# A change to a kernel

A Trainium2 kernel in raw Bass. Each change is traced through the code before it is run; then its result is given, and at the end why.

## The inputs

From the reference program:

~~~python
kernel_name = 'mk_flamingo_gated_d1_seqx_r8_2e7cfa'
~~~

The reference program's inputs, by name, type and shape:

~~~text
x: float32 [32, 128, 128]
ctx_1024: float32 [32, 120, 128]
fside_1xSxS2_0: float32 [1, 128, 120]
g_xattn: float32 [1]
g_ffn: float32 [1]
L0_xattn_W1: float32 [128, 128]
L0_xattn_b1: float32 [128]
L0_xattn_W2: float32 [128, 128]
L0_xattn_b2: float32 [128]
L0_ffn_w1: float32 [512, 128]
L0_ffn_b1: float32 [512]
L0_ffn_w2: float32 [128, 512]
L0_ffn_b2: float32 [128]
~~~

## The kernel

This version passes the check below. Lines that stand in the diff are not repeated here, as marked.

~~~python
# ... lines 1 to 3 stand in the diff
ALU = mybir.AluOpType
ACT = mybir.ActivationFunctionType
# ... lines 6 to 16 stand in the diff
XQ_ON_POOL = [4, 4, 4, 4, 4, 4, 4, 2, 2]
RELU_ON_ACT = [3, 3, 4, 3, 4, 3, 3, 4, 3]
RESULT_ON_DVE = [1, 1, 1, 1, 1, 1, 1, 1, 1]
# ... lines 20 to 31 stand in the diff
    def before(self, g):
        return sum(self[:g])
def flamingo_gated_block(nc, x, ctx_kT, ctx_v, attn_par, mlp_par, mask, g_attn, g_ffn, fb2, out):
    P = x.shape[0]
    D = ctx_kT.shape[0]
    K = mask.shape[1]
    B = x.shape[1] // D
    G = len(TILES)
    START = [sum(TILES[:g]) for g in range(G + 1)]
    TG = max(TILES)
    LOAD = 2 * TG
    C = mlp_par.shape[1] // (P + D)
    N = TG * D
    SM_SCALE = float(D) ** -0.5
    XN_POOL, XQ_POOL = Share(XN_ON_POOL), Share(XQ_ON_POOL)
    XN_DVE, XQ_DVE = (Share(t - n for t, n in zip(TILES, part)) for part in (XN_ON_POOL, XQ_ON_POOL))
    RELU_ACT = [Share(int(c < n) for n in RELU_ON_ACT) for c in range(C)]
    RELU_DVE = [Share(int(c >= n) for n in RELU_ON_ACT) for c in range(C)]
# ... lines 50 to 56 stand in the diff
        def pb(name, shape, dt=F32):
            return es.enter_context(nc.psum_tensor(name, shape, dt))
        def sem(name):
            return es.enter_context(nc.semaphore(name))
        x_sb = sb("x_sb", [P, B * D])
        kT_sb = sb("kT_sb", [D, B * K])
        v_sb = sb("v_sb", [K, B * D])
        y_sb = sb("y_sb", [P, B * D])
        mask_sb = sb("mask_sb", [P, K])
        mask_neg = sb("mask_neg", [P, K])
        ap_sb = sb("ap_sb", list(attn_par.shape))
        mp_sb = sb("mp_sb", list(mlp_par.shape))
        W2T_sb, W1_sb = ap_sb[:, 0:D], ap_sb[:, D:2 * D]
# ... lines 70 to 83 stand in the diff
        bc_wide = sb("bc_wide", [D, P])
        M = sb("M", [D, D])
        M_sum = sb("M_sum", [D, 1])
        wv = sb("wv", [D, 1])
        bb = sb("bb", [P, 1])
        u, u_D = sb("u", [D, 1]), sb("u_D", [D, 1])
        Mk = sb("Mk", [D, D])
        wk_0, wk_neg = sb("wk_0", [D, 1]), sb("wk_neg", [D, 1])
# ... lines 92 to 98 stand in the diff
            return [sb(f"{name}_{i}", shape, dt) for i in range(2)]
        st1, mv1 = pair("st1", [P, TG, 6]), pair("mv1", [P, TG, 2])
        ve1, nm1, rs1 = pair("ve1", [P, TG]), pair("nm1", [P, TG]), pair("rs1", [P, TG])
        xn = pair("xn", [P, N])
        xaT = pair("xaT", [D, N])
        kpT = pair("kpT", [D, TG * K])
        sc = pair("sc", [P, TG, K])
        mn = pair("mn", [P, TG])
        pr = pair("pr", [P, TG, K])
        den, rec = pair("den", [P, TG]), pair("rec", [P, TG])
        prT = pair("prT", [K, N])
# ... lines 110 to 119 stand in the diff
        bank_O = pb("bank_O", [P, N])
        bank_H = [pb(f"bank_H{c}", [P, N]) for c in range(C)]
        xqT_ps = bank_H[0][:, 0:N // 2].bitcast(BF16)
        x_in = [sem(f"x_in{g}") for g in range(G)]
        kT_in = [sem(f"kT_in{i}") for i in range(B // LOAD)]
        v_in = [sem(f"v_in{i}") for i in range(B // LOAD)]
        ap_in, mp_in, fb2_in, gate_in, mask_in, y_out = (
# ... lines 127 to 133 stand in the diff
        xT_out, kp_out, exp_done, pT_out, xqT_out, y_act = (
            sem(n) for n in ("xT_out", "kp_out", "exp_done", "pT_out", "xqT_out", "y_act"))
# ... lines 136 to 145 stand in the diff
            if RELU_ACT[c][g]:
                engine.wait_ge(h_act[c], RELU_ACT[c].before(g + 1))
            else:
# ... lines 149 to 154 stand in the diff
            return slice((START[g] + j) * n, (START[g] + j + 1) * n)
        def cols(g, n=D):
            return slice(0, TILES[g] * n)
        def schedule(once={}, **stages):
            steps = [(DUE[name], name, once[name], ()) for name in once]
            for name, stage in stages.items():
                run, share = stage if isinstance(stage, tuple) else (stage, [1] * G)
                steps += [(DUE[name] + GROUP_DUE[g], name, run, (g,)) for g in range(G) if share[g]]
            for _, _, step, group in sorted(steps, key=lambda s: s[:2]):
                step(*group)
        block = es.enter_context(nc.Block())
        @block.sync
        def _(sp):
            def load_x(g):
                sp.dma_start(x_sb[:, of(g)], x[:, of(g)]).then_inc(x_in[g], 16)
            def load_ctx(i):
                ks, vs = slice(i * LOAD * K, (i + 1) * LOAD * K), slice(i * LOAD * D, (i + 1) * LOAD * D)
                sp.dma_start(kT_sb[:, ks], ctx_kT[:, ks]).then_inc(kT_in[i], 16)
                sp.dma_start(v_sb[:, vs], ctx_v[:, vs]).then_inc(v_in[i], 16)
            for g in range(G):
                load_x(g)
                if g == 2:
                    sp.dma_start(mp_sb[:, :], mlp_par).then_inc(mp_in, 16)
                elif g % 2 == 1 and g // 2 < B // LOAD:
                    load_ctx(g // 2)
            for g in range(G):
                if Y_DVE[g]:
                    sp.wait_ge(y_dve, Y_DVE.before(g + 1))
                else:
                    sp.wait_ge(y_pool, Y_ACT.before(g + 1))
                sp.dma_start(out[:, of(g)], y_sb[:, of(g)]).then_inc(y_out, 16)
            sp.wait_ge(y_out, 16 * G)
        @block.gpsimd
        def _(pool):
            nc.gpsimd.memset(zeros_h[:, :], 0.0).then_inc(zeros_up, 1)
            nc.gpsimd.memset(half[:, :], -0.5).then_inc(consts, 1)
            nc.gpsimd.memset(ident[:, :], 0.0).then_inc(consts, 1)
            pool.wait_ge(consts, 2)
            nc.gpsimd.affine_select(out=ident[:, :], in_=ident[:, :], compare_op=ALU.not_equal, fill=1.0,
# ... lines 194 to 199 stand in the diff
                i, t = g % 2, cols(g, 1)
                pool.wait_ge(mv1_done, START[g + 1])
                if g >= 2:
                    if XN_POOL.before(g - 1):
                        pool.wait_ge(xn_pool, XN_POOL.before(g - 1))
                    if XN_DVE.before(g - 1):
                        pool.wait_ge(xn_dve, XN_DVE.before(g - 1))
                nc.gpsimd.tensor_scalar(ve1[i][:, t], mv1[i][:, t, 1], EPS, 1.0, ALU.add, ALU.mult).then_inc(ve1_done, 1)
                nc.gpsimd.tensor_scalar(nm1[i][:, t], mv1[i][:, t, 0], -1.0, 0.0, ALU.mult, ALU.add).then_inc(ve1_done, 1)
                pool.wait_ge(ve1_done, 2 * g + 2)
                nc.gpsimd.tensor_tensor(rs1[i][:, t], ve1[i][:, t], half[:, t], ALU.pow).then_inc(rs1_done, 1)
            def normalise_pool(g):
                i = g % 2
                pool.wait_ge(rs1_done, g + 1)
                if g >= 2:
                    pool.wait_ge(xT_ready, g - 1)
                for j in range(XN_POOL[g]):
                    nc.gpsimd.tensor_scalar(xn[i][:, tile(j)], x_sb[:, of(g, j)], nm1[i][:, j:j + 1],
                                            rs1[i][:, j:j + 1], ALU.add, ALU.mult).then_inc(xn_pool, 1)
            def rstd2(g):
                i, t = g % 2, cols(g, 1)
                pool.wait_ge(mv2_done, START[g + 1])
                if g >= 2:
                    if XQ_POOL.before(g - 1):
                        pool.wait_ge(xq_pool, XQ_POOL.before(g - 1))
                    if XQ_DVE.before(g - 1):
                        pool.wait_ge(xq_dve, XQ_DVE.before(g - 1))
                nc.gpsimd.tensor_scalar(ve2[i][:, t], mv2[i][:, t, 1], EPS, ACT_SCALE ** -2, ALU.add,
                                        ALU.mult).then_inc(ve2_done, 1)
                nc.gpsimd.tensor_scalar(nm2[i][:, t], mv2[i][:, t, 0], -1.0, 0.0, ALU.mult, ALU.add).then_inc(ve2_done, 1)
                pool.wait_ge(ve2_done, 2 * g + 2)
# ... lines 231 to 241 stand in the diff
                nc.gpsimd.tensor_tensor(y_sb[:, of(g)], y_sb[:, of(g)], x_sb[:, of(g)], ALU.add).then_inc(y_pool, 1)
            schedule(rstd1=rstd1, rstd2=rstd2, add_residual=(add_residual, Y_ACT), normalise_pool=(normalise_pool, XN_POOL),
                     quantise_pool=(quantise_pool, XQ_POOL))
        @block.tensor
        def _(pe):
            def keep_warm(n):
                for _ in range(n):
                    nc.tensor.matmul(bank_A[0:P // 2, 0:P // 2], zeros_h[:, :], zeros_h[:, :], start=True, stop=True)
            pe.wait_ge(zeros_up, 1)
            keep_warm(50)
            last_in_T = [None]
            def fold_mm1():
                pe.wait_ge(ap_in, 16)
                nc.tensor.matmul(bank_H[0][:, 0:D], W2T_sb, W1_sb, start=True, stop=True)
                nc.tensor.matmul(bank_H[1][:, 0:1], W2T_sb, b1_sb, start=True, stop=True).then_inc(fold_mm, 1)
            def fold_mm2():
                pe.wait_ge(fold_cp, 3)
                nc.tensor.matmul(bank_H[2][:, 0:D], Wc[:, :], Wc[:, :], start=True, stop=True)
                nc.tensor.matmul(bank_H[3][:, 0:1], Wc[:, :], bc[:, :], start=True, stop=True)
                nc.tensor.matmul(bank_O[:, 0:1], bc_wide[:, :], bc[:, :], start=True, stop=True).then_inc(fold_mm, 1)
            def fold_mm3():
                pe.wait_ge(fold_cp, WV_UP)
                nc.tensor.matmul(bank_H[0][:, 0:1], ones[:, :], wv[:, :], start=True, stop=True).then_inc(fold_mm, 1)
            def transpose_x(g):
                if g == 0:
                    pe.wait_ge(ident_up, 1)
                if last_in_T[0]:
                    pe.wait_ge(*last_in_T[0])
                last_in_T[0] = (xT_out, g + 1)
                for j in range(TILES[g]):
                    if j < XN_POOL[g]:
                        pe.wait_ge(xn_pool, XN_POOL.before(g) + j + 1)
                    else:
                        pe.wait_ge(xn_dve, XN_DVE.before(g) + j - XN_POOL[g] + 1)
                    mm = nc.tensor.transpose(bank_T[:, tile(j)], xn[g % 2][:, tile(j)], ident[:, :])
                mm.then_inc(xT_ready, 1)
            def project_keys(g):
                if g == 0:
                    pe.wait_ge(fold_cp, MK_UP)
                pe.wait_ge(kT_in[(START[g + 1] - 1) // LOAD], 16)
                if last_in_T[0]:
                    pe.wait_ge(*last_in_T[0])
                last_in_T[0] = (kp_out, g + 1)
                nc.tensor.matmul(bank_T[:, cols(g, K)], Mk[:, :], kT_sb[:, of(g, n=K)],
                                 start=True, stop=True).then_inc(kp_ready, 1)
            def scores(g):
                pe.wait_ge(xT_out, g + 1)
                pe.wait_ge(kp_out, g + 1)
                if g:
                    pe.wait_ge(masked, START[g])
                for j in range(TILES[g]):
                    mm = nc.tensor.matmul(bank_S[:, j * K:(j + 1) * K], xaT[g % 2][:, tile(j)],
                                          kpT[g % 2][:, j * K:(j + 1) * K], start=True, stop=True)
                mm.then_inc(s_ready, 1)
            def transpose_probs(g):
                if g:
                    pe.wait_ge(x2_done, START[g])
                for j in range(TILES[g]):
                    pe.wait_ge(exp_done, START[g] + j + 1)
                    mm = nc.tensor.transpose(bank_A[0:K, tile(j)], pr[g % 2][:, j, :], ident[:, :])
                mm.then_inc(pT_ready, 1)
            def attend(g):
                pe.wait_ge(pT_out, g + 1)
                pe.wait_ge(v_in[(START[g + 1] - 1) // LOAD], 16)
                for j in range(TILES[g]):
                    mm = nc.tensor.matmul(bank_A[:, tile(j)], prT[g % 2][:, tile(j)], v_sb[:, of(g, j)],
# ... lines 308 to 350 stand in the diff
                     hidden=hidden, mlp_out=mlp_out)
        @block.scalar
        def _(act):
            act.dma_start(ap_sb[:, :], attn_par).then_inc(ap_in, 16)
            act.dma_start(mask_sb[:, :], mask).then_inc(mask_in, 16)
            act.dma_start(gates[:, 0:1], g_attn.partition_broadcast(P)).then_inc(gate_in, 16)
            act.dma_start(gates[:, 1:2], g_ffn.partition_broadcast(P)).then_inc(gate_in, 16)
            act.dma_start(fb2_sb[:, :], fb2).then_inc(fb2_in, 16)
            act.wait_ge(gate_in, 32)
            nc.scalar.activation(tg[:, :], gates[:, :], ACT.Tanh).then_inc(gated, 1)
            act.wait_ge(gated, 1)
            nc.scalar.mul(tg_out[:, :], tg[:, 1:2], 1.0 / (ACT_SCALE * W_SCALE)).then_inc(tg_out_up, 1)
            act.wait_ge(ident_up, 1)
# ... lines 364 to 372 stand in the diff
                    act.wait_ge(s_ready, g - 1)
                nc.scalar.add(xaT[g % 2][:, cols(g)], bank_T[:, cols(g)], 1.0).then_inc(xT_out, 1)
            def copy_keys(g):
                if g == 0:
                    act.wait_ge(fold_cp, FOLDS)
                act.wait_ge(kp_ready, g + 1)
                if g >= 2:
                    act.wait_ge(s_ready, g - 1)
                nc.scalar.activation(kpT[g % 2][:, cols(g, K)], bank_T[:, cols(g, K)], ACT.Identity,
                                     scale=-1.0, bias=wk_neg[:, :]).then_inc(kp_out, 1)
            def exponentials(g):
                i = g % 2
                if g >= 2:
                    act.wait_ge(pT_ready, g - 1)
                    act.wait_ge(rec_done, g - 1)
                for j in range(TILES[g]):
                    act.wait_ge(masked, START[g] + j + 1)
                    nc.scalar.activation(pr[i][:, j, :], sc[i][:, j, :], ACT.Exp, scale=-1.0, bias=mn[i][:, j:j + 1],
                                         accum_out=den[i][:, j:j + 1]).then_inc(exp_done, 1)
            def copy_probsT(g):
                act.wait_ge(pT_ready, g + 1)
                if g >= 2:
                    act.wait_ge(pv_ready, g - 1)
                nc.scalar.activation(prT[g % 2][:, cols(g)], bank_A[0:K, cols(g)], ACT.Copy, scale=tg[0:K, 0:1]).then_inc(pT_out, 1)
            def copy_xqT(g):
# ... lines 398 to 413 stand in the diff
                nc.scalar.activation(y_sb[:, of(g)], bank_O[:, cols(g)], ACT.Copy, scale=tg_out[:, 0:1]).then_inc(y_act, 1)
            schedule(once=dict(scale_weights=scale_weights), scale_mlp=(scale_mlp, Y_ACT),
                     copy_xT=copy_xT, copy_keys=copy_keys, exponentials=exponentials, copy_probsT=copy_probsT,
# ... lines 417 to 422 stand in the diff
                for j in range(TILES[g]):
                    dve.wait_ge(st_done, START[g] + j + 1)
                    nc.vector.bn_aggr(mv[g % 2][:, j, :], st[g % 2][:, j, :]).then_inc(mv_done, 1)
            def stats1(g):
                dve.wait_ge(x_in[g], 16)
                if g >= 2:
                    dve.wait_ge(ve1_done, 2 * (g - 1))
                    if XN_DVE.before(g - 1):
                        dve.wait_ge(xn_dve, XN_DVE.before(g - 1))
                layer_stats(g, st1, mv1, st1_done, mv1_done)
            def normalise_dve(g):
                i = g % 2
                dve.wait_ge(rs1_done, g + 1)
                if g >= 2:
                    dve.wait_ge(xT_ready, g - 1)
                for j in range(XN_POOL[g], TILES[g]):
                    nc.vector.tensor_scalar(xn[i][:, tile(j)], x_sb[:, of(g, j)], mv1[i][:, j, 0:1],
                                            rs1[i][:, j:j + 1], ALU.subtract, ALU.mult).then_inc(xn_dve, 1)
            def fold_cp1():
                dve.wait_ge(fold_mm, 1)
                nc.vector.tensor_copy(Wc[:, :], bank_H[0][:, 0:D]).then_inc(fold_cp, 1)
                nc.vector.tensor_tensor(bc[:, :], bank_H[1][:, 0:1], b2_sb, ALU.add).then_inc(fold_cp, 1)
                dve.wait_ge(consts, CONSTS)
                dve.wait_ge(fold_cp, 2)
                nc.vector.tensor_scalar(bc_wide[:, :], ones[:, :], bc[:, 0:1], None, ALU.mult).then_inc(fold_cp, 1)
            def fold_cp2():
                dve.wait_ge(fold_mm, 2)
                nc.vector.tensor_scalar(wv[:, :], bank_H[3][:, 0:1], SM_SCALE, None, ALU.mult).then_inc(fold_cp, 1)
                nc.vector.tensor_scalar(M[:, :], bank_H[2][:, 0:D], SM_SCALE, 0.0, ALU.mult, ALU.add,
                                        accum_out=M_sum[:, :]).then_inc(fold_cp, 1)
                nc.vector.tensor_scalar(bb[:, :], bank_O[:, 0:1], SM_SCALE / D, None, ALU.mult).then_inc(fold_cp, 1)
                dve.wait_ge(fold_cp, 5)
                nc.vector.tensor_tensor(u[:, :], wv[:, :], M_sum[:, :], ALU.subtract).then_inc(fold_cp, 1)
                dve.wait_ge(fold_cp, 7)
                nc.vector.tensor_scalar(u_D[:, :], u[:, :], 1.0 / D, None, ALU.mult).then_inc(fold_cp, 1)
                dve.wait_ge(fold_cp, 8)
                nc.vector.tensor_scalar(Mk[:, :], M[:, :], u_D[:, 0:1], None, ALU.add).then_inc(fold_cp, 1)
            def fold_cp3():
                dve.wait_ge(fold_mm, 3)
                nc.vector.scalar_tensor_tensor(out=wk_0[:, :], in0=bank_H[0][:, 0:1], scalar=1.0 / D, in1=bb[:, :],
# ... lines 463 to 475 stand in the diff
                    dve.wait_ge(mask_up, 1)
                if g >= 2:
                    dve.wait_ge(exp_done, START[g - 1])
                dve.wait_ge(s_ready, g + 1)
                for j in range(TILES[g]):
                    nc.vector.tensor_tensor_reduce(sc[i][:, j, :], bank_S[:, j * K:(j + 1) * K], mask_neg[:, :],
                                                   1.0, HIGHEST, ALU.add, ALU.min, mn[i][:, j:j + 1]).then_inc(masked, 1)
            def reciprocals(g):
                dve.wait_ge(exp_done, START[g + 1])
                if g >= 2:
                    dve.wait_ge(x2_done, START[g - 1])
                nc.vector.reciprocal(rec[g % 2][:, cols(g, 1)], den[g % 2][:, cols(g, 1)]).then_inc(rec_done, 1)
            def residual(g):
                i = g % 2
                dve.wait_ge(rec_done, g + 1)
                dve.wait_ge(pv_ready, g + 1)
                for j in range(TILES[g]):
                    nc.vector.scalar_tensor_tensor(out=x_sb[:, of(g, j)], in0=bank_A[:, tile(j)],
                                                   scalar=rec[i][:, j:j + 1], in1=x_sb[:, of(g, j)],
                                                   op0=ALU.mult, op1=ALU.add).then_inc(x2_done, 1)
            def stats2(g):
                dve.wait_ge(x2_done, START[g + 1])
                if g >= 2:
                    dve.wait_ge(ve2_done, 2 * (g - 1))
                    if XQ_DVE.before(g - 1):
                        dve.wait_ge(xq_dve, XQ_DVE.before(g - 1))
                layer_stats(g, st2, mv2, st2_done, mv2_done)
# ... lines 503 to 539 stand in the diff
                    dve.wait_ge(tg_out_up, 1)
# ... lines 541 to 550 stand in the diff
    import concourse.bacc as bacc
    from concourse.bass_utils import run_bass_kernel_spmd
    a = {k: np.asarray(v) for k, v in inputs.items()}
    Bn, S, D = a["x"].shape
    S2 = a["ctx_1024"].shape[1]
    HID = a["L0_ffn_w1"].shape[0]
    P, C = 128, HID // 128
    c = np.ascontiguousarray
    arrays = {
        "x": c(a["x"].transpose(1, 0, 2).reshape(S, Bn * D)),
        "ctx_kT": c(a["ctx_1024"].transpose(2, 0, 1).reshape(D, Bn * S2)),
        "ctx_v": c(a["ctx_1024"].transpose(1, 0, 2).reshape(S2, Bn * D)),
        "attn_par": np.concatenate([a["L0_xattn_W2"].T, a["L0_xattn_W1"], a["L0_xattn_b1"].reshape(D, 1),
                                    a["L0_xattn_b2"].reshape(D, 1)], axis=1),
        "mlp_par": np.concatenate([a["L0_ffn_w1"].T,
                                   a["L0_ffn_w2"].T.reshape(C, P, D).transpose(1, 0, 2).reshape(P, C * D),
                                   a["L0_ffn_b1"].reshape(C, P).T], axis=1),
        "mask": c(a["fside_1xSxS2_0"].reshape(S, S2)),
        "g_attn": c(a["g_xattn"]),
        "g_ffn": c(a["g_ffn"]),
        "fb2": c(a["L0_ffn_b2"].reshape(1, D)),
    }
    nc = bacc.Bacc("TRN2", target_bir_lowering=False, num_devices=1)
    args = [nc.dram_tensor(f"in_{n}", v.shape, mybir.dt.from_np(v.dtype), kind="ExternalInput").ap()
            for n, v in arrays.items()]
    out = nc.dram_tensor("out_y", (S, Bn * D), F32, kind="ExternalOutput").ap()
    flamingo_gated_block(nc, *args, out)
    r = run_bass_kernel_spmd(nc, [{f"in_{n}": v for n, v in arrays.items()}], core_ids=[0])
    y = r.results[0]["out_y"]
    return c(y.reshape(S, Bn, D).transpose(1, 0, 2))
~~~

## The check

Each version is built for the chip and then run in the instruction-level simulator with its race detector on. The run must end, and the outputs must be finite and agree with the reference within bounds. A version can fail by a data race, a semaphore race, a deadlock, NaN or inf, wrong values, a read of memory that it has not written, or a refusal by the build. The simulator fills memory that was never written with NaN and refuses most reads of bytes that still belong to an earlier tile.

## Change 1, to the kernel above

~~~diff
--- before.py
+++ after.py
@@ -1,3 +1,4 @@
+import struct
 from contextlib import ExitStack
 import concourse.bass as bass
 from concourse import mybir
@@ -6,11 +7,14 @@
 F32 = mybir.dt.float32
 BF16 = mybir.dt.bfloat16
 I16 = mybir.dt.int16
+I8 = mybir.dt.int8
 EPS = 1e-5
 ACT_SCALE = 16.0
 W_SCALE = 64.0
 HIGHEST = 3.4028234663852886e38
-LO, HI = -128.0, 127.0
+BYTE_BASE = 128.0
+BYTE_BITS = 0x4300
+BYTE_PAIR = struct.unpack("<f", struct.pack("<HH", BYTE_BITS, BYTE_BITS))[0]
 GROUP_DUE = [0, 479, 973, 1479, 1977, 2457, 2988, 3461, 4000]
 TILES = [4, 4, 4, 4, 4, 4, 4, 2, 2]
 XN_ON_POOL = [3, 4, 2, 3, 4, 3, 3, 1, 2]
@@ -20,12 +24,12 @@
 DUE = dict(
     quantise_dve=0, stats1=452, fold_cp1=550, rstd1=1184, normalise_dve=1227, fold_cp2=1271,
     fold_cp3=1294, normalise_pool=1422, copy_xT=1576, keep_warm0=1782, fold_mm1=1803, copy_keys=1831,
-    keep_warm2=1832, fold_mm2=1946, row_maxima=2121, scale_weights=2267, clip_weights=2420,
+    keep_warm2=1832, fold_mm2=1946, row_maxima=2121, scale_weights=2267, widen_weights=2420, split_base=2975, fold_base=3020,
     exponentials=2438, transpose_x=2531, keep_warm5=2532, copy_probsT=2725, reciprocals=2736,
     keep_warm1=2813, fold_mm3=2818, project_keys=2850, keep_warm4=2871, residual=2976, stats2=3001,
-    keep_warm3=3005, scores=3049, scale_mlp=3283, clip_xq=3531, rstd2=3651, quantise_pool=3671,
+    keep_warm3=3005, scores=3049, scale_mlp=3283, rstd2=3651, quantise_pool=3671,
     add_residual=3672, transpose_probs=3683, copy_xqT=3877, attend=3951, hidden_sums3=4014, relu0=4158,
-    relu1=4165, clip_h0=4200, relu3=4219, relu2=4292, clip_h1=4478, result=4735, transpose_xq=4916,
+    relu1=4165, relu3=4219, relu2=4292, result=4735, transpose_xq=4916,
     hidden_sums2=4920, hidden=5146, mlp_out=5878,
 )
 class Share(list):
@@ -50,7 +54,7 @@
     Y_DVE, Y_ACT = Share(int(v) for v in RESULT_ON_DVE), Share(int(not v) for v in RESULT_ON_DVE)
     WARMERS = 6
     WV_UP, MK_UP, FOLDS = 4, 9, 11
-    CONSTS, QUANTS = 4, 4
+    CONSTS, QUANTS = 5, 4
     with ExitStack() as es:
         def sb(name, shape, dt=F32):
             return es.enter_context(nc.sbuf_tensor(name, shape, dt))
@@ -70,14 +74,20 @@
         b1_sb, b2_sb = ap_sb[:, 2 * D:2 * D + 1], ap_sb[:, 2 * D + 1:2 * D + 2]
         gates = sb("gates", [P, 2])
         tg = sb("tg", [P, 2])
-        mp_16 = sb("mp_16", list(mlp_par.shape), I16)
-        w_q = sb("w_q", [P, C * (P + D)], BF16)
-        w1_q, w2_q = w_q[:, 0:C * P], w_q[:, C * P:C * (P + D)]
+        mp_8 = sb("mp_8", list(mlp_par.shape), I8)
+        w1_q = sb("w1_q", [P, C * P], BF16)
+        w2_q = sb("w2_q", [P, C * D], BF16)
         fb1_q = sb("fb1_q", [P, C])
-        fb1_8 = sb("fb1_8", [P, C])
         fb2_sb = sb("fb2_sb", [1, D])
-        fb2_16 = sb("fb2_16", [1, D], I16)
+        fb2_8 = sb("fb2_8", [1, D], I8)
         fb2_q = sb("fb2_q", [1, D], BF16)
+        corr = sb("corr", [3 * 32, D])
+        corr_hi = sb("corr_hi", [3 * 32, D], BF16)
+        corr_r1 = sb("corr_r1", [3 * 32, D])
+        corr_mid = sb("corr_mid", [3 * 32, D], BF16)
+        corr_h = sb("corr_h", [3 * 32, D], BF16)
+        less_base = sb("less_base", [P, 3 * 32], BF16)
+        pick_h = sb("pick_h", [3 * 32, P], BF16)
         tg_out = sb("tg_out", [P, 1])
         Wc = sb("Wc", [D, D])
         bc = sb("bc", [D, 1])
@@ -92,7 +102,7 @@
         ident = sb("ident", [P, P])
         ident_h = sb("ident_h", [P, P], BF16)
         ones = sb("ones", [P, P])
-        sixteen_h = sb("sixteen_h", [1, P], BF16)
+        sixteen_h = sb("sixteen_h", [1, 3 * 32], BF16)
         zeros_h = sb("zeros_h", [P, P // 2], BF16)
         half = sb("half", [P, TG])
         def pair(name, shape, dt=F32):
@@ -110,10 +120,10 @@
         st2, mv2 = pair("st2", [P, TG, 6]), pair("mv2", [P, TG, 2])
         ve2, nm2, rs2 = pair("ve2", [P, TG]), pair("nm2", [P, TG]), pair("rs2", [P, TG])
         xq16 = pair("xq16", [P, N], I16)
-        xq = pair("xq", [P, N], BF16)
         xqT = pair("xqT", [D, N], BF16)
-        h16 = pair("h16", [P, C, N], I16)
-        hq = pair("hq", [P, C, N], BF16)
+        h16 = pair("h16", [P, C * N], I16)
+        def low_byte(t, cols):
+            return t[:, cols].bitcast(I8)[:, 0::2]
         bank_T = pb("bank_T", [P, 512])
         bank_S = pb("bank_S", [P, TG * K])
         bank_A = pb("bank_A", [P, N])
@@ -127,7 +137,8 @@
             sem(n) for n in ("ap_in", "mp_in", "fb2_in", "gate_in", "mask_in", "y_out"))
         zeros_up, consts, ident_up, ident_h_up, gated, tg_out_up, mask_up = (
             sem(n) for n in ("zeros_up", "consts", "ident_up", "ident_h_up", "gated", "tg_out_up", "mask_up"))
-        fold_mm, fold_cp, quant16, quantd = (sem(n) for n in ("fold_mm", "fold_cp", "quant16", "quantd"))
+        fold_mm, fold_cp, quant8, quantd = (sem(n) for n in ("fold_mm", "fold_cp", "quant8", "quantd"))
+        bytes_up, pick_up, corr_mm, corr_cp = (sem(n) for n in ("bytes_up", "pick_up", "corr_mm", "corr_cp"))
         xT_ready, kp_ready, s_ready, pT_ready, pv_ready, xqT_ready, h_ready, o_ready = (
             sem(n) for n in ("xT_ready", "kp_ready", "s_ready", "pT_ready", "pv_ready", "xqT_ready", "h_ready",
                              "o_ready"))
@@ -136,10 +147,8 @@
         h_act = [sem(f"h_act{c}") for c in range(C)]
         st1_done, mv1_done, xn_dve, masked, rec_done, x2_done = (
             sem(n) for n in ("st1_done", "mv1_done", "xn_dve", "masked", "rec_done", "x2_done"))
-        st2_done, mv2_done, xq_dve, xq_done, y_dve = (
-            sem(n) for n in ("st2_done", "mv2_done", "xq_dve", "xq_done", "y_dve"))
+        st2_done, mv2_done, xq_dve, y_dve = (sem(n) for n in ("st2_done", "mv2_done", "xq_dve", "y_dve"))
         h_dve = [sem(f"h_dve{c}") for c in range(C)]
-        hq_done = [sem(f"hq_done{k}") for k in range(C // 2)]
         ve1_done, rs1_done, xn_pool, ve2_done, rs2_done, xq_pool, y_pool = (
             sem(n) for n in ("ve1_done", "rs1_done", "xn_pool", "ve2_done", "rs2_done", "xq_pool", "y_pool"))
         def wait_chunk(engine, c, g):
@@ -149,6 +158,8 @@
                 engine.wait_ge(h_dve[c], RELU_DVE[c].before(g + 1))
         def tile(j):
             return slice(j * D, (j + 1) * D)
+        def hcols(c, g):
+            return slice(c * N, c * N + TILES[g] * D)
         def of(g, j=None, n=D):
             if j is None:
                 return slice(START[g] * n, START[g + 1] * n)
@@ -194,6 +205,7 @@
                                     base=0, pattern=[[-1, P]], channel_multiplier=1).then_inc(ident_up, 1)
             nc.gpsimd.memset(ones[:, :], 1.0).then_inc(consts, 1)
             nc.gpsimd.memset(sixteen_h[:, :], 16.0).then_inc(consts, 1)
+            nc.gpsimd.memset(less_base[:, :], -BYTE_BASE).then_inc(consts, 1)
             pool.wait_ge(mask_in, 16)
             nc.gpsimd.tensor_scalar(mask_neg[:, :], mask_sb[:, :], -1.0, 0.0, ALU.mult, ALU.add).then_inc(mask_up, 1)
             def rstd1(g):
@@ -231,11 +243,13 @@
                 nc.gpsimd.tensor_tensor(rs2[i][:, t], ve2[i][:, t], half[:, t], ALU.pow).then_inc(rs2_done, 1)
             def quantise_pool(g):
                 i = g % 2
+                if g == 0:
+                    pool.wait_ge(bytes_up, 4)
                 pool.wait_ge(rs2_done, g + 1)
                 if g >= 2:
-                    pool.wait_ge(xq_done, g - 1)
+                    pool.wait_ge(xqT_ready, g - 1)
                 for j in range(XQ_POOL[g]):
-                    nc.gpsimd.tensor_scalar(xq16[i][:, tile(j)], x_sb[:, of(g, j)], nm2[i][:, j:j + 1],
+                    nc.gpsimd.tensor_scalar(low_byte(xq16[i], tile(j)), x_sb[:, of(g, j)], nm2[i][:, j:j + 1],
                                             rs2[i][:, j:j + 1], ALU.add, ALU.mult).then_inc(xq_pool, 1)
             def add_residual(g):
                 pool.wait_ge(y_act, Y_ACT.before(g + 1))
@@ -308,43 +322,53 @@
                                           start=True, stop=True)
                 mm.then_inc(pv_ready, 1)
             def transpose_xq(g):
-                pe.wait_ge(xq_done, g + 1)
+                if XQ_POOL[g]:
+                    pe.wait_ge(xq_pool, XQ_POOL.before(g + 1))
+                if XQ_DVE[g]:
+                    pe.wait_ge(xq_dve, XQ_DVE.before(g + 1))
                 if g == 0:
                     pe.wait_ge(ident_h_up, 1)
                     pe.wait_ge(fold_cp, FOLDS)
                 else:
                     wait_chunk(pe, 0, g - 1)
                 for j in range(TILES[g]):
-                    mm = nc.tensor.transpose(xqT_ps[:, tile(j)], xq[g % 2][:, tile(j)], ident_h[:, :])
+                    mm = nc.tensor.transpose(xqT_ps[:, tile(j)], xq16[g % 2][:, tile(j)].bitcast(BF16), ident_h[:, :])
                 mm.then_inc(xqT_ready, 1)
             def hidden(g):
                 pe.wait_ge(xqT_out, g + 1)
                 for c in range(C):
                     if g == 0 and c == 0:
-                        pe.wait_ge(quantd, 1)
+                        pe.wait_ge(quantd, QUANTS)
                     elif g and c:
                         wait_chunk(pe, c, g - 1)
                     nc.tensor.matmul(bank_H[c][:, cols(g)], w1_q[:, c * P:(c + 1) * P], xqT[g % 2][:, cols(g)],
                                      start=True, stop=True).then_inc(h_ready, 1)
+            def fold_base():
+                pe.wait_ge(fold_cp, FOLDS)
+                pe.wait_ge(consts, CONSTS)
+                pe.wait_ge(quantd, QUANTS)
+                for c in range(C):
+                    nc.tensor.matmul(bank_O[0:96, 0:D], less_base[:, :], w2_q[:, c * D:(c + 1) * D], start=(c == 0), stop=False)
+                nc.tensor.matmul(bank_O[0:96, 0:D], sixteen_h[:, :], fb2_q[:, :], start=False, stop=True).then_inc(corr_mm, 1)
             def mlp_out(g):
                 if g == 0:
-                    pe.wait_ge(quantd, QUANTS)
-                    pe.wait_ge(consts, CONSTS)
+                    pe.wait_ge(pick_up, 4)
+                    pe.wait_ge(corr_cp, 7)
                 elif Y_DVE[g - 1]:
                     pe.wait_ge(y_dve, Y_DVE.before(g))
                 else:
                     pe.wait_ge(y_act, Y_ACT.before(g))
                 for j in range(TILES[g]):
-                    nc.tensor.matmul(bank_O[:, tile(j)], sixteen_h[:, :], fb2_q[:, :], start=(j == 0), stop=False)
+                    nc.tensor.matmul(bank_O[:, tile(j)], pick_h[:, :], corr_h[:, :], start=(j == 0), stop=False)
                 for c in range(C):
-                    if c % 2 == 0:
-                        pe.wait_ge(hq_done[c // 2], g + 1)
+                    wait_chunk(pe, c, g)
                     for j in range(TILES[g]):
-                        mm = nc.tensor.matmul(bank_O[:, tile(j)], hq[g % 2][:, c, tile(j)],
+                        at = slice(c * N + j * D, c * N + (j + 1) * D)
+                        mm = nc.tensor.matmul(bank_O[:, tile(j)], h16[g % 2][:, at].bitcast(BF16),
                                               w2_q[:, c * D:(c + 1) * D], start=False,
                                               stop=(j == TILES[g] - 1 and c == C - 1))
                 mm.then_inc(o_ready, 1)
-            schedule(once=dict(fold_mm1=fold_mm1, fold_mm2=fold_mm2, fold_mm3=fold_mm3,
+            schedule(once=dict(fold_mm1=fold_mm1, fold_mm2=fold_mm2, fold_mm3=fold_mm3, fold_base=fold_base,
                                **{f"keep_warm{w}": lambda: keep_warm(16) for w in range(WARMERS)}),
                      transpose_x=transpose_x, project_keys=project_keys, scores=scores,
                      transpose_probs=transpose_probs, attend=attend, transpose_xq=transpose_xq,
@@ -364,9 +388,9 @@
             nc.scalar.copy(ident_h[:, :], ident[:, :]).then_inc(ident_h_up, 1)
             def scale_weights():
                 act.wait_ge(mp_in, 16)
-                nc.scalar.activation(mp_16[:, :], mp_sb[:, :], ACT.Copy, scale=W_SCALE).then_inc(quant16, 1)
+                nc.scalar.activation(mp_8[:, :], mp_sb[:, :], ACT.Copy, scale=W_SCALE).then_inc(quant8, 1)
                 act.wait_ge(fb2_in, 16)
-                nc.scalar.activation(fb2_16[:, :], fb2_sb[:, :], ACT.Copy, scale=W_SCALE).then_inc(quant16, 1)
+                nc.scalar.activation(fb2_8[:, :], fb2_sb[:, :], ACT.Copy, scale=W_SCALE).then_inc(quant8, 1)
             def copy_xT(g):
                 act.wait_ge(xT_ready, g + 1)
                 if g >= 2:
@@ -398,16 +422,17 @@
                 act.wait_ge(xqT_ready, g + 1)
                 if g >= 2:
                     act.wait_ge(h_ready, C * (g - 1))
-                nc.scalar.copy(xqT[g % 2][:, cols(g)], xqT_ps[:, cols(g)]).then_inc(xqT_out, 1)
+                nc.scalar.copy(xqT[g % 2][:, cols(g)], low_byte(xqT_ps, cols(g))).then_inc(xqT_out, 1)
             def relu(c):
                 def stage(g):
                     if g == 0 and c == 0:
                         act.wait_ge(quantd, QUANTS)
+                        act.wait_ge(bytes_up, 4)
                     act.wait_ge(h_ready, C * g + c + 1)
                     if g >= 2:
-                        act.wait_ge(hq_done[c // 2], g - 1)
-                    nc.scalar.activation(h16[g % 2][:, c, cols(g)], bank_H[c][:, cols(g)], ACT.Relu, bias=fb1_q[:, c:c + 1],
-                                         scale=1.0 / W_SCALE).then_inc(h_act[c], 1)
+                        act.wait_ge(o_ready, g - 1)
+                    nc.scalar.activation(low_byte(h16[g % 2], hcols(c, g)), bank_H[c][:, cols(g)], ACT.Relu,
+                                         bias=fb1_q[:, c:c + 1]).then_inc(h_act[c], 1)
                 return stage
             def scale_mlp(g):
                 act.wait_ge(o_ready, g + 1)
@@ -417,6 +442,12 @@
                      copy_xqT=copy_xqT, **{f"relu{c}": (relu(c), RELU_ACT[c]) for c in range(C)})
         @block.vector
         def _(dve):
+            for t in xq16 + h16:
+                nc.vector.memset(t[:, :].bitcast(F32), BYTE_PAIR).then_inc(bytes_up, 1)
+            nc.vector.memset(pick_h[:, :], 0.0).then_inc(pick_up, 1)
+            dve.wait_ge(pick_up, 1)
+            for p in range(3):
+                nc.vector.memset(pick_h[32 * p:32 * p + 1, :], 1.0).then_inc(pick_up, 1)
             def layer_stats(g, st, mv, st_done, mv_done):
                 for j in range(TILES[g]):
                     nc.vector.bn_stats(st[g % 2][:, j, :], x_sb[:, of(g, j)]).then_inc(st_done, 1)
@@ -463,13 +494,27 @@
                                                op0=ALU.mult, op1=ALU.subtract).then_inc(fold_cp, 1)
                 dve.wait_ge(fold_cp, 10)
                 nc.vector.tensor_tensor(wk_neg[:, :], wk_0[:, :], wv[:, :], ALU.subtract).then_inc(fold_cp, 1)
-            def clip_weights():
-                dve.wait_ge(quant16, 2)
-                nc.vector.tensor_scalar(w_q[:, :], mp_16[:, 0:C * (P + D)], HI, LO, ALU.min, ALU.max).then_inc(quantd, 1)
-                nc.vector.tensor_scalar(fb1_8[:, :], mp_16[:, C * (P + D):], HI, LO, ALU.min, ALU.max).then_inc(quantd, 1)
-                nc.vector.tensor_scalar(fb2_q[:, :], fb2_16[:, :], HI, LO, ALU.min, ALU.max).then_inc(quantd, 1)
-                dve.wait_ge(quantd, 2)
-                nc.vector.tensor_scalar(fb1_q[:, :], fb1_8[:, :], ACT_SCALE / W_SCALE, None, ALU.mult).then_inc(quantd, 1)
+            def widen_weights():
+                dve.wait_ge(quant8, 2)
+                nc.vector.tensor_scalar(w1_q[:, :], mp_8[:, 0:C * P], 1.0 / W_SCALE, None, ALU.mult).then_inc(quantd, 1)
+                nc.vector.tensor_copy(w2_q[:, :], mp_8[:, C * P:C * (P + D)]).then_inc(quantd, 1)
+                nc.vector.tensor_scalar(fb1_q[:, :], mp_8[:, C * (P + D):], ACT_SCALE / W_SCALE, None,
+                                        ALU.mult).then_inc(quantd, 1)
+                nc.vector.tensor_copy(fb2_q[:, :], fb2_8[:, :]).then_inc(quantd, 1)
+            def split_base():
+                dve.wait_ge(corr_mm, 1)
+                nc.vector.tensor_copy(corr[:, :], bank_O[0:96, 0:D]).then_inc(corr_cp, 1)
+                dve.wait_ge(corr_cp, 1)
+                nc.vector.tensor_copy(corr_hi[:, :], corr[:, :]).then_inc(corr_cp, 1)
+                dve.wait_ge(corr_cp, 2)
+                nc.vector.tensor_tensor(corr_r1[:, :], corr[:, :], corr_hi[:, :], ALU.subtract).then_inc(corr_cp, 1)
+                dve.wait_ge(corr_cp, 3)
+                nc.vector.tensor_copy(corr_mid[:, :], corr_r1[:, :]).then_inc(corr_cp, 1)
+                dve.wait_ge(corr_cp, 4)
+                nc.vector.tensor_copy(corr_h[0:32, :], corr_hi[0:32, :]).then_inc(corr_cp, 1)
+                nc.vector.tensor_copy(corr_h[32:64, :], corr_mid[32:64, :]).then_inc(corr_cp, 1)
+                nc.vector.tensor_tensor(corr_h[64:96, :], corr_r1[64:96, :], corr_mid[64:96, :],
+                                        ALU.subtract).then_inc(corr_cp, 1)
             def row_maxima(g):
                 i = g % 2
                 if g == 0:
@@ -503,37 +548,23 @@
             def quantise_dve(g):
                 i = g % 2
                 dve.wait_ge(rs2_done, g + 1)
-                if g >= 2:
-                    dve.wait_ge(xq_done, g - 1)
+                if g < 2:
+                    dve.wait_ge(bytes_up, 4)
+                else:
+                    dve.wait_ge(xqT_ready, g - 1)
                 for j in range(XQ_POOL[g], TILES[g]):
-                    nc.vector.tensor_scalar(xq16[i][:, tile(j)], x_sb[:, of(g, j)], mv2[i][:, j, 0:1],
+                    nc.vector.tensor_scalar(low_byte(xq16[i], tile(j)), x_sb[:, of(g, j)], mv2[i][:, j, 0:1],
                                             rs2[i][:, j:j + 1], ALU.subtract, ALU.mult).then_inc(xq_dve, 1)
             def hidden_sums(c):
                 def stage(g):
-                    if g == 0:
+                    if g < 2:
                         dve.wait_ge(quantd, QUANTS)
+                        dve.wait_ge(bytes_up, 4)
+                    else:
+                        dve.wait_ge(o_ready, g - 1)
                     dve.wait_ge(h_ready, C * g + c + 1)
-                    if g >= 2:
-                        dve.wait_ge(hq_done[c // 2], g - 1)
-                    nc.vector.tensor_scalar(h16[g % 2][:, c, cols(g)], bank_H[c][:, cols(g)], 1.0 / W_SCALE, fb1_q[:, c:c + 1],
-                                            ALU.mult, ALU.add).then_inc(h_dve[c], 1)
-                return stage
-            def clip_xq(g):
-                if XQ_POOL[g]:
-                    dve.wait_ge(xq_pool, XQ_POOL.before(g + 1))
-                if XQ_DVE[g]:
-                    dve.wait_ge(xq_dve, XQ_DVE.before(g + 1))
-                if g >= 2:
-                    dve.wait_ge(xqT_ready, g - 1)
-                nc.vector.tensor_scalar(xq[g % 2][:, cols(g)], xq16[g % 2][:, cols(g)], HI, LO, ALU.min, ALU.max).then_inc(xq_done, 1)
-            def clip_h(k):
-                def stage(g):
-                    wait_chunk(dve, 2 * k, g)
-                    wait_chunk(dve, 2 * k + 1, g)
-                    if g >= 2:
-                        dve.wait_ge(o_ready, g - 1)
-                    nc.vector.tensor_scalar(hq[g % 2][:, 2 * k:2 * k + 2, cols(g)], h16[g % 2][:, 2 * k:2 * k + 2, cols(g)], HI, 0.0,
-                                            ALU.min, ALU.max).then_inc(hq_done[k], 1)
+                    nc.vector.tensor_scalar(low_byte(h16[g % 2], hcols(c, g)), bank_H[c][:, cols(g)],
+                                            fb1_q[:, c:c + 1], 0.0, ALU.add, ALU.max).then_inc(h_dve[c], 1)
                 return stage
             def result(g):
                 if Y_DVE.before(g) == 0:
@@ -541,10 +572,11 @@
                 dve.wait_ge(o_ready, g + 1)
                 nc.vector.scalar_tensor_tensor(out=y_sb[:, of(g)], in0=bank_O[:, cols(g)], scalar=tg_out[:, 0:1],
                                                in1=x_sb[:, of(g)], op0=ALU.mult, op1=ALU.add).then_inc(y_dve, 1)
-            schedule(once=dict(fold_cp1=fold_cp1, fold_cp2=fold_cp2, fold_cp3=fold_cp3, clip_weights=clip_weights),
+            schedule(once=dict(fold_cp1=fold_cp1, fold_cp2=fold_cp2, fold_cp3=fold_cp3, widen_weights=widen_weights,
+                               split_base=split_base),
                      stats1=stats1, normalise_dve=(normalise_dve, XN_DVE), row_maxima=row_maxima,
                      reciprocals=reciprocals, residual=residual, stats2=stats2, quantise_dve=(quantise_dve, XQ_DVE),
-                     clip_xq=clip_xq, result=(result, Y_DVE), **{f"clip_h{k}": clip_h(k) for k in range(C // 2)},
+                     result=(result, Y_DVE),
                      **{f"hidden_sums{c}": (hidden_sums(c), RELU_DVE[c]) for c in range(C) if any(RELU_DVE[c])})
 def kernel(**inputs):
     import numpy as np
~~~

### Trace

1. Hunks in order.
   - Header: `I8`, `BYTE_BASE`, `BYTE_BITS`, `BYTE_PAIR` come in and `LO, HI` go.
   - `DUE`: `clip_*` go; `widen_weights=2420`, `split_base=2975` and `fold_base=3020` come in.
   - `CONSTS` goes from 4 to 5.
   - Buffers: `mp_8`, `w1_q`, `w2_q`, `fb2_8`, the `corr*` tiles, `less_base`, `pick_h`; flat `h16`; `xq` and `hq` are removed; `low_byte` is new.
   - Semaphores: `quant8`, `bytes_up`, `pick_up`, `corr_mm`, `corr_cp` come in; `xq_done` and `hq_done` go.
   - Pool: a `less_base` memset; `quantise_pool` writes low bytes.
   - PE: `transpose_xq` reads `xq16` as bf16; `hidden` waits for all of `quantd`; `fold_base` is new on `bank_O`; `mlp_out` reads `pick_h`, `corr_h` and `h16`.
   - ACT: `scale_weights` to int8; `copy_xqT` and `relu` on low bytes.
   - DVE: opening memsets, `widen_weights`, `split_base`, `hidden_sums` with a max; the clips are removed.

2. Does the byte encoding give the right number? bf16 0x4300 is 128, and a low byte q of 0..127 gives 128+q with unit steps. Hidden values are non-negative on both engines (`ACT.Relu`; `ALU.add, ALU.max` with 0.0), so `h16` read as bf16 is 128+q. Signed `xq16` values are never used arithmetically as bf16: the transpose moves their bits and `copy_xqT` takes byte 0 of each pair as int8. The Trainium skill's PSUM page allows ScalarE to read any dtype at a multiple of its element size, so the stride-2 int8 read is legal. Whether a float-to-int8 write saturates is not stated, and it matters only outside -128..127.

3. Does the base cancel? `fold_base` sums -128·w2 over the C chunks and adds 16·fb2 into `bank_O[0:96, 0:D]`. `split_base` forms hi, mid and the remainder, and puts them in rows 0–31, 32–63 and 64–95 of `corr_h`. `pick_h` is 1.0 in rows 0, 32 and 64, so the product is hi+mid+lo in every output row. The integers stay below 2^24, so three bf16 parts carry the sum. The arithmetic closes.

4. Counts. `bytes_up`: `xq16 + h16` are four tiles, hence 4, matching the waits. `pick_up`: 1+3 = 4. `corr_cp`: four singles and three final writes are 7, matching `mlp_out`. `quantd`: four increments in `widen_weights`, equal to `QUANTS`. `consts`: `half`, `ident`, `ones`, `sixteen_h`, `less_base` are 5. No count is short.

5. Reuse of buffers once the clips are gone. `xq16[i]` at g>=2 is overwritten after `xqT_ready >= g-1`, which is the transpose of group g-2. `h16[i]` waits for `o_ready >= g-1`, the last matmul reading group g-2. For group 0, `transpose_xq` waits for `xq_pool` 4; `XQ_ON_POOL` equals `TILES`, so `quantise_dve` never runs. `bank_O` is written by `fold_base` after `fold_cp` 11, hence after the read for `bb`. `split_base` reads it after `corr_mm`, and `mlp_out` follows `corr_cp` 7. Each of these is ordered.

6. Operand placement of the new DVE writes: `pick_h` rows start at 0, 32 and 64; `corr_h[64:96]` takes both inputs at partition 64, the same quadrant, so the Vector page's different-quadrant hang does not apply. The 96-row `bank_O` output lies in quadrants 0–2 of one bank.

7. Static order, as each engine's steps are sorted by `DUE[name] + GROUP_DUE[g]`. PE around the new step:
   - `fold_mm3` 2818, `project_keys(0)` 2850, `keep_warm4` 2871, `keep_warm3` 3005
   - `transpose_x(1)` 2531+479 = 3010
   - `fold_base` 3020
   - `scores(0)` 3049

   Every engine instruction queues behind the waits in front of it, so `scores(0)` is not issued until `fold_base` has passed its waits: `fold_cp` 11, `consts` 5, `quantd` 4.

8. Who brings `quantd` to 4? Only `widen_weights`, DVE at 2420, which itself waits for `quant8` 2 from `scale_weights`, ACT at 2267. On ACT the earlier steps are `copy_xT(0)` 1576, `copy_keys(0)` 1831 and `copy_xT(1)` 2055. The last needs `xT_ready` 2 from `transpose_x(1)` at PE 3010, before 3020. So the ACT leg closes: `quant8` reaches 2.

9. The DVE leg. Steps before `widen_weights`:
   - `stats1(0)` 452, `fold_cp1` 550, `stats1(1)` 931
   - `normalise_dve(0)` 1227, `fold_cp2` 1271, `fold_cp3` 1294
   - `stats1(2)` 1425, `stats1(3)` 1931
   - `row_maxima(0)` 2121, `normalise_dve(2)` 1227+973 = 2200
   - `widen_weights` 2420

   `row_maxima(0)` contains `dve.wait_ge(s_ready, g + 1)`, so it needs `s_ready >= 1`. Can anything other than `scores` raise `s_ready`? The only increment is `mm.then_inc(s_ready, 1)` in `scores`, and `scores(0)` is at PE 3049, behind `fold_base`.

10. The circle: PE holds at `pe.wait_ge(quantd, QUANTS)` in `fold_base` with `quantd` at 0. DVE holds at `s_ready` 1 in `row_maxima(0)`, and `widen_weights` is behind it. `scores(0)` is behind `fold_base`. In the old code the first PE wait on `quantd` was in `hidden` at 5146, well after `scores(0)`, so this edge is new. No timing can break it, since both queues are fixed.

11. Remaining place: `split_base` at DVE 2975 waits for `corr_mm`, later on the same queue; it adds another PE dependence but is never reached.

12. Weighing: the arithmetic, counts and reuse waits close. The one certain fault is the cycle PE `fold_base` → DVE `widen_weights` → DVE `row_maxima(0)` → PE `scores(0)`, met on every schedule before any output. The int8 saturation question would come only later. The forecast is that the run stops in a deadlock.

Verdict before the run: it deadlocks (chance of passing: 3 in 100).

### Result

The version deadlocked.

~~~text
DeadlockException: Deadlock detected!
simulate(): machine quiescent with 32 timeline(s) still parked — deadlock:
  core 0 I-1103: parked on SemWait { wait: SyncWait { sync_type: semaphore, id: 139, ant_name: Some("kp_ready"), wait_mode: sem_ge_imm, wait_value: Some(2), wait_reg: None }, receive_overhead_ns: 8 }
  core 0 I-1451: parked on SemWait { wait: SyncWait { sync_type: semaphore, id: 140, ant_name: Some("s_ready"), wait_mode: sem_ge_imm, wait_value: Some(1), wait_reg: None }, receive_overhead_ns: 7 }
  core 0 I-147: parked on SemWait { wait: SyncWait { sync_type: semaphore, id: 157, ant_name: Some("mv1_done"), wait_mode: sem_ge_imm, wait_value: Some(20), wait_reg: None }, receive_overhead_ns: 8 }
[cut]
~~~

## Trying a fix

Step 10 found this cycle. The message's `s_ready` 1 is DVE's `row_maxima(0)`; `kp_ready` 2 is ACT's `copy_keys(1)` and `mv1_done` 20 is Pool's `rstd1(4)`, both stalled downstream. `fold_base` must follow `scores(0)`, due 3049; 3060 supplies that.

~~~diff
--- before.py
+++ after.py
@@ -25,5 +25,5 @@
     quantise_dve=0, stats1=452, fold_cp1=550, rstd1=1184, normalise_dve=1227, fold_cp2=1271,
     fold_cp3=1294, normalise_pool=1422, copy_xT=1576, keep_warm0=1782, fold_mm1=1803, copy_keys=1831,
-    keep_warm2=1832, fold_mm2=1946, row_maxima=2121, scale_weights=2267, widen_weights=2420, split_base=2975, fold_base=3020,
+    keep_warm2=1832, fold_mm2=1946, row_maxima=2121, scale_weights=2267, widen_weights=2420, split_base=2975, fold_base=3060,
     exponentials=2438, transpose_x=2531, keep_warm5=2532, copy_probsT=2725, reciprocals=2736,
     keep_warm1=2813, fold_mm3=2818, project_keys=2850, keep_warm4=2871, residual=2976, stats2=3001,
~~~

With 3060, `scores(0)` releases `row_maxima(0)`, then `widen_weights` brings `quantd` to 4. `fold_base` still precedes `scores(1)` at 3528, but `widen_weights` at 2420 is queued ahead of `row_maxima(1)` at 2600, so `row_maxima(1)` and `split_base` at 2975 can both complete. No count or buffer changes. The later `o_ready` waits also follow the queue order. The remaining risk is numerical: the int8 conversions past the byte range, which the deadlock hid. A pass is likely. Chance of passing: 84 in 100.

The patched version passed the check.

The run confirms that the one changed due time lets the program end with outputs within the bounds; the patched version was not run on a chip. The patch cures the fault and gives up no part of the change, only the earlier place of `fold_base`. "`fold_base` must follow `scores(0)`" is too strong: `widen_weights` queued before `row_maxima(0)`, due 2121, would also break the circle, though no run tested it.

## Why change 1 failed

The deciding rule comes from the code: `schedule` sorts each engine's steps by due time, so a step's waits also hold back everything queued behind it. Before the change the first PE wait on `quantd` stood in `hidden=5146`, well behind `scores(0)`. The new due time removes the cycle; it does not hide it. A chip would hang on the order of change 1 too, because the waits can never be satisfied.

The trace in hindsight. The forecast of a deadlock was right, and steps 7 to 10 decided it. The message also bears out step 8: ACT had passed `scale_weights` at 2267, since it is parked in `copy_keys(1)` at 2310. Step 11 rightly noted the further dependence of `split_base` on `corr_mm`. The patched version leaves that step at 2975, which is safe because neither `fold_base` at 3060 nor any PE step ahead of it needs anything that DVE queues behind `split_base`. The int8 saturation doubt of step 2 was unsettled by the failing run; the patched version met the bounds in the simulator, which shows nothing about a chip.

To carry over. When a step is added to or moved in one engine's queue, check that everything its waits need, directly or through other steps, is queued ahead of any wait for work that stands behind that step.
